# A change to a kernel

A Trainium2 kernel in raw Bass. Each change is traced through the code before it is run; then its result is given, and at the end why.

## The inputs

From the reference program:

~~~python
kernel_name = 'mk_prb_d1_jaxref_r8_3805f0'
~~~

The reference program's inputs, by name, type and shape:

~~~text
L0_attn_x: float32 [16, 512, 128]
L0_attn_Wq: float32 [128, 128]
L0_attn_bq: float32 [128]
L0_attn_Wk: float32 [128, 128]
L0_attn_bk: float32 [128]
L0_attn_Wv: float32 [128, 128]
L0_attn_bv: float32 [128]
L0_attn_Wo: float32 [128, 128]
L0_attn_bo: float32 [128]
L0_ffn_wqkv: float32 [2, 128, 1536]
L0_ffn_q_scale: float32 [2, 64]
L0_ffn_k_scale: float32 [2, 64]
L0_ffn_wo: float32 [2, 512, 128]
L0_ffn_ln_g: float32 [2, 128]
L0_ffn_ln_b: float32 [2, 128]
L0_ffn_w1: float32 [2, 128, 682]
L0_ffn_b1: float32 [2, 682]
L0_ffn_w2: float32 [2, 341, 128]
L0_ffn_b2: float32 [2, 128]
~~~

## The kernel

This version passes the check below. Parts that the changes do not touch are left out, as marked.

~~~python
from contextlib import ExitStack
import concourse.bass as bass
from concourse import mybir
ALU = mybir.AluOpType
ACT = mybir.ActivationFunctionType
AX_X = mybir.AxisListType.X
F32 = mybir.dt.float32
F32R = mybir.dt.float32r
BF16 = mybir.dt.bfloat16
P = 128
B, S, E = 16, 512, 128
NB = S // P
H, D = 16, 8
DEPTH, LH, LD, WIN = 2, 8, 64, 64
INNER = LH * LD
NPAIR = LH // 2
NW = S // WIN
HW = NW // 2
HID = 341
HT = 3
QK_SCALE = 8.0
EPS = 1e-5
TINY = 1e-24
MASKED = -2.0 ** 124
RING = 8
SCALE = float(D) ** -0.5
PERIOD = 12
NU = 2 * DEPTH
EARLY = 12
def schedule():
    at = []
    for u in range(NU):
        unit = []
        for b in range(NB):
            unit += [(2 * b - 1, 6, ("project", u, b)), (2 * b, 5, ("rope", u, b)), (2 * b + 1, 4, ("qk_t", u, b))]
        for d in range(8):
            unit += [(d + 2, 3, ("scores", u, d)), (d + 3, 0, ("scale", u, d)), (d + 4, 2, ("probs_t", u, d)), (d + 6, 1, ("values", u, d))]
        unit += [(-2, 8, ("shift", u)), (14, 4, ("out_local", u)), (15, 7, ("center", u)), (16, 7, ("variance", u)),
                 (17, 7, ("spread", u)), (18, 7, ("up", u, 0)), (18, 7, ("up", u, 1)), (18, 7, ("up", u, 2)), (20, 4, ("down", u))]
        if u >= NU - 2:
            unit += [(14, 8, ("load_again", u % 2)), (18, 9, ("attn_t", u % 2)),
                     (21, 7, ("attn_out", u % 2)), (22, 7, ("final", u % 2))]
        at += [(slot + PERIOD * u, rank, step) for slot, rank, step in unit]
    for c in range(2):
        o = PERIOD * c
        at += [(o - 12, 8, ("load", c)), (o - 8, 8, ("norm_x", c)), (24 + 2 * o, 9, ("attn_load", c))]
        for b in range(NB):
            at += [(o + (-5, -4, -3, -1)[b], 7, ("qkv_full", c, b)), (2 * o + 6 * b, 9, ("scores_full", c, b)),
                   (2 * o + 6 * b + 3, 9, ("values_full", c, b))]
    at.sort(key=lambda e: e[:2])
    early = [step for slot, _, step in at if slot < EARLY]
    once = sorted([(slot + PERIOD * NU * (slot < EARLY), rank, step) for slot, rank, step in at], key=lambda e: e[:2])
    return early, [step for _, _, step in once]
def taker(step, k):
    kind = step[0]
    if kind in ("norm_x", "project", "center", "attn_t", "scores"):
        return "act"
    if kind in ("qk_t", "up"):
        return ("act", "dve")[k]
    if kind == "probs_t":
        return ("act", "dve")[step[2] % 2]
    if kind == "values":
        return ("dve", "act")[step[2] % 2]
    return "dve"
BANKS = {"norm_x": 1, "qkv_full": 1, "project": 3, "qk_t": 2, "scores": 1, "probs_t": 1, "values": 1, "out_local": 1,
         "center": 1, "variance": 1, "spread": 1, "up": 2, "down": 1, "attn_t": 1, "attn_out": 1, "final": 1}
PREPS = 8 + 4 * DEPTH
class Segment:
    def __init__(self, steps):
        self.steps = steps
        self.place = {step: n for n, step in enumerate(steps)}
        self.fills = [(step, k) for step in steps for k in range(BANKS.get(step[0], 0))]
        self.number = {fill: n for n, fill in enumerate(self.fills)}
        while len(self.fills) % RING:
            self.fills.append(self.fills[-RING])
BEFORE, PASS = [Segment(steps) for steps in schedule()]
class Signal:
    def __init__(self, sem, events, unit=1, ahead=0):
        self.sem, self.unit, self.ahead, self.number, self.total = sem, unit, ahead, {}, {}
        for segment in (BEFORE, PASS):
            n, number = 0, {}
            for step in segment.steps:
                if events(step):
                    number[step] = n
                    n += events(step)
            self.number[segment], self.total[segment] = number, unit * n
        self.first, self.per = ahead + self.total[BEFORE], self.total[PASS]
class Count:
    def __init__(self, segment, eng=None, i=None, signals=()):
        self.segment, self.base, self.step = segment, {}, None
        for signal in signals:
            if signal.per not in self.base:
                count = eng.alloc_register(f"{str(eng.engine).split('.')[-1]}_passes_times_{signal.per}")
                eng.reg_alu(count, i, signal.per, ALU.mult)
                self.base[signal.per] = eng.snap(count)
    def __call__(self, signal, step, m=1):
        place = self.segment.place
        if self.segment is BEFORE:
            if step not in place or place[step] > place[self.step]:
                assert signal.ahead > 0, (self.step, step)
                return signal.ahead
            return signal.ahead + signal.unit * (signal.number[BEFORE][step] + m)
        n = signal.first + signal.unit * (signal.number[PASS][step] + m)
        if place[step] > place[self.step]:
            n -= signal.per
        assert n > 0, (self.step, step)
        return self.base[signal.per] + n
def back(step, n, per_unit):
    kind, u, b = step
    u, b = divmod((u * per_unit + b - n) % (NU * per_unit), per_unit)
    return kind, u, b
def full_before(step, n):
    c, b = divmod((step[1] * NB + step[2] - n) % (2 * NB), NB)
    return "values_full", c, b
def build(nc, t, out):
    with ExitStack() as ctx:
        def sb(name, shape, dt=F32):
            return ctx.enter_context(nc.sbuf_tensor("sb_" + name, shape, dt))
        signals = []
        def signal(name, kinds, events=1, unit=1, ahead=0):
            count = events if callable(events) else (lambda step: events)
            s = Signal(ctx.enter_context(nc.semaphore(name)), lambda step: count(step) if step[0] in kinds else 0, unit, ahead)
            signals.append(s)
            return s
# ... lines 125 to 144 left out
        qkvf = sb("qkvf", [P, 2, NB, 3, H, D])
        pr = sb("pr", [P, H * H * D])
        sf, ef = sb("sf", [P, H, H]), sb("ef", [P, H, H])
        nmf, sumf, rf = sb("nmf", [P, H]), sb("sumf", [P, H]), sb("rf", [P, H])
        of, ofs = sb("of", [P, H, D]), sb("ofs", [P, 2, H, D])
# ... lines 150 to 159 left out
        pT = sb("pT", [P, 2, HW, P])
        oTl = sb("oTl", [P, NPAIR, S])
# ... lines 162 to 170 left out
        ring = [ctx.enter_context(nc.psum_tensor(f"ring{k}", [P, S], F32)) for k in range(RING)]
        scratch = nc.dram_tensor("heads_scratch", (H, S, D), F32, kind="Internal").ap()
        s_w = ctx.enter_context(nc.semaphore("weights_loaded"))
        s_set = ctx.enter_context(nc.semaphore("memory_set"))
        s_prep = ctx.enter_context(nc.semaphore("weights_split"))
        s_va = ctx.enter_context(nc.semaphore("constants_set"))
# ... lines 177 to 179 left out
        s_stats = signal("stats_done", ("norm_x",), 4)
        s_rstd = signal("rstd_done", ("norm_x",))
        s_xn = signal("xn_done", ("norm_x",))
        s_xh = signal("x_high_done", ("norm_x",))
        s_xl = signal("x_low_done", ("norm_x",))
        s_fs = signal("full_scores_steps", ("scores_full",), 4)
        s_exp = signal("full_exponentials", ("scores_full",))
        s_fv = signal("full_values_steps", ("values_full",), 5, ahead=1)
        s_heads = [signal(f"heads_stored_{k}", ("values_full",), lambda step, k=k: step[2] % 2 == k, unit=16, ahead=16) for k in range(2)]
        s_orow = signal("heads_loaded", ("attn_load",), unit=16, ahead=32)
# ... lines 190 to 201 left out
        s_hs = signal("h_shifted", ("out_local",))
        s_sq2 = signal("centred_squares", ("center",))
        s_rs = signal("mlp_rstd", ("variance",))
        s_diag = signal("rstd_diagonals", ("variance",))
        s_tn = signal("mlp_norm_steps", ("spread",), 2)
        s_mh = signal("mlp_high", ("spread",))
        filled = signal("ring_filled", BANKS, lambda step: BANKS[step[0]])
        taken_by = {who: signal(f"{who}_took_bank", BANKS, lambda step, who=who: sum(taker(step, k) == who for k in range(BANKS[step[0]])))
                    for who in ("act", "dve")}
        for s in (filled, *taken_by.values()):
            s.ahead = s.per
            s.first += s.per
        def bank(count, step, k=0):
            return ring[count.segment.number[step, k] % RING]
        def took(step, k=0):
            return taken_by[taker(step, k)].sem
        def taken(count, step, k=0):
            who = taker(step, k)
            return count(taken_by[who], step, sum(taker(step, q) == who for q in range(k + 1)))
        def user_before(count, step, k=0):
            return count.segment.fills[(count.segment.number[step, k] - RING) % len(count.segment.fills)]
        def took_before(count, step, k=0):
            return took(*user_before(count, step, k))
        def free(count, step, k=0):
            return taken(count, *user_before(count, step, k))
# ... lines 227 to 253 left out
                loads.append((scale_rows[:, l, 1, k, 0:32], row[:, 32:64].to_broadcast([P, 32])))
                loads.append((scale_rows[:, l, 1, k, 32:64], row[:, 0:32].to_broadcast([P, 32])))
        LOADS = len(loads)
        def local_out(count, step, copy):
            _, u, d = step
            b, pair = d // 2, 2 * (d % 2)
            ps = bank(count, step)[:, :].rearrange("p (a w h i) -> p a w h i", a=2, w=2, h=2)
            dst = oTl[:, pair:pair + 2, b * P:(b + 1) * P].rearrange("p a (w i) -> p a w i", w=2)
            copy(dst[0:64], ps[0:64, :, :, 0, :])
            copy(dst[64:128], ps[64:128, :, :, 1, :]).then_inc(took(step), 1)
        def all_done(eng):
            for s in signals:
                if s.first > s.ahead:
                    eng.wait_ge(s.sem, s.first)
        block = ctx.enter_context(nc.Block())
        @block.sync
        def _(sp):
            sp.wait_ge(s_set, 3)
            for dst, src in loads:
                sp.dma_start(dst, src, allow_slow_non_contiguous=True).then_inc(s_w, 16)
            def run(count, this, following):
                for step in count.segment.steps:
                    kind, count.step = step[0], step
                    if kind == "load":
                        c = step[1]
                        sp.wait_ge(filled.sem, count(filled, ("norm_x", c)))
                        sp.dma_start(xt[:, c, :, :], x_pairs[following, c:c + 1].rearrange("j c p n e -> p (j c n) e")).then_inc(s_x[c].sem, 16)
                    if kind == "load_again":
                        c = step[1]
                        sp.wait_ge(s_store.sem, count(s_store, ("final", 1 - c)))
                        sp.dma_start(ob[:, :, :], x_pairs[this, c:c + 1].rearrange("j c p n e -> p (j c n) e")).then_inc(s_xr.sem, 16)
                    if kind == "values_full":
                        _, c, b = step
                        sp.wait_ge(s_fv.sem, count(s_fv, step, 5))
                        sp.dma_start(scratch.rearrange("h t d -> t h d")[b * P:(b + 1) * P], ofs[:, b % 2, :, :]).then_inc(s_heads[b % 2].sem, 16)
                    if kind == "project":
                        _, u, b = step
                        sp.wait_ge(took(step, 2), taken(count, step, 2))
                        sp.dma_start(vs[64:128, b, :], v[0:64, b, :]).then_inc(s_vs[b].sem, 16)
                        if b + 1 < NB:
                            sp.wait_ge(filled.sem, count(filled, ("values", (u - 1) % NU, 2 * b + 3)))
                            sp.dma_start(vs[0:64, b + 1, :], v[64:128, b, :]).then_inc(s_vs[b + 1].sem, 16)
                    if kind == "final":
                        c = step[1]
                        sp.wait_ge(took(step), taken(count, step))
                        sp.dma_start(out_pairs[this, c:c + 1].rearrange("j c p n e -> p (j c n) e"), ob[:, :, :]).then_inc(s_store.sem, 16)
# ... lines 300 to 313 left out
        def _(pool):
# ... lines 315 to 319 left out
            def run(count):
                for step in count.segment.steps:
                    kind, count.step = step[0], step
                    if kind == "norm_x":
                        pool.wait_ge(s_stats.sem, count(s_stats, step, 4))
                        nc.gpsimd.tensor_tensor(rs4[:], ve4[:], half[:], ALU.pow).then_inc(s_rstd.sem, 1)
                    if kind == "rope":
                        _, u, b = step
                        q = qk[:, b % 2, :]
                        qh3 = q.rearrange("p (h d) -> p h d", d=LD)
                        pool.wait_ge(s_rot.sem, count(s_rot, step))
                        nc.gpsimd.tensor_tensor(q, q, t2[:], ALU.add).then_inc(s_rope.sem, 1)
                        pool.wait_ge(s_ssq.sem, count(s_ssq, step, 2))
                        nc.gpsimd.tensor_tensor(rn[:], ssq[:, 1, :], half[:, 0:1].to_broadcast([P, 16]), ALU.pow).then_inc(s_rope.sem, 1)
                        pool.wait_ge(s_rope.sem, count(s_rope, step, 2))
                        nc.gpsimd.tensor_tensor(qh3, qh3, rn[:, :, None].to_broadcast([P, 16, LD]), ALU.mult).then_inc(s_rope.sem, 1)
                    if kind == "scale":
                        d = step[2]
                        pool.wait_ge(s_rl.sem, count(s_rl, step))
                        pb = pl[:, d % 2, :, :]
                        nc.gpsimd.tensor_tensor(pb, pb, rl[:, d % 2, :, None].to_broadcast([P, HW, P]), ALU.mult).then_inc(s_pl.sem, 1)
                    if kind == "variance":
                        pool.wait_ge(took(step), taken(count, step))
                        nc.gpsimd.tensor_tensor(rsq[:], veps[:], half[:], ALU.pow).then_inc(s_rs.sem, 1)
            pool.wait_ge(s_va, 5)
            run(Count(BEFORE))
            all_done(pool)
# ... lines 347 to 349 left out
        def _(act):
            def copy(dst, src):
                return nc.scalar.activation(dst, src, ACT.Copy)
            def run(count):
                for step in count.segment.steps:
                    kind, count.step = step[0], step
                    if kind == "norm_x":
                        c = step[1]
                        act.wait_ge(filled.sem, count(filled, step))
                        copy(xT[c][:], bank(count, step)[:]).then_inc(took(step), 1)
                        act.wait_ge(took(step), taken(count, step))
                        act.wait_ge(filled.sem, count(filled, ("qkv_full", 1 - c, NB - 1)))
                        copy(xh[:], xT[c][:]).then_inc(s_xh.sem, 1)
                    if kind == "shift":
                        u = step[1]
                        src = xT[u % 2]
                        if u < 2:
                            act.wait_ge(took(("norm_x", u)), taken(count, ("norm_x", u)))
                        else:
                            act.wait_ge(took(("down", u - 2)), taken(count, ("down", u - 2)))
                        act.wait_ge(filled.sem, count(filled, ("project", (u - 1) % NU, NB - 1), 3))
                        copy(hh[0:64, :], src[0:64, :])
                        copy(hh[64:128, 1:S], src[64:128, 0:S - 1]).then_inc(s_hh.sem, 1)
                    if kind == "project":
                        _, u, b = step
                        for k in range(2):
                            act.wait_ge(filled.sem, count(filled, step, k + 1))
                            if k == 0:
                                act.wait_ge(filled.sem, count(filled, ("qk_t",) + back(step, 2, NB)[1:], 2))
                            copy(qk[:, b % 2, k * 512:(k + 1) * 512], bank(count, step, k)[:]).then_inc(took(step, k), 1)
                        act.wait_ge(filled.sem, count(filled, step, 3))
                        act.wait_ge(filled.sem, count(filled, ("values", (u - 1) % NU, min(2 * b + 3, 7))))
                        copy(v[:, b, :], bank(count, step, 2)[:]).then_inc(took(step, 2), 1)
                        act.wait_ge(took(step, 1), taken(count, step, 1))
                        act.wait_ge(s_ssq.sem, count(s_ssq, ("rope",) + back(step, 1, NB)[1:], 1))
                        nc.scalar.activation(sq[:], qk[:, b % 2, :], ACT.Square).then_inc(s_sq.sem, 1)
                    if kind == "qk_t":
# ... lines 387 to 389 left out
                        before = back(step, 2, NB)
                        act.wait_ge(filled.sem, count(filled, ("scores", before[1], 2 * before[2] + 1)))
                        copy(qbd[0:64, b % 2, :, :, 0, :], ps[0:64])
                        copy(qbd[64:128, b % 2, :, :, 1, :], ps[64:128]).then_inc(took(step, 0), 1)
                    if kind == "scores":
                        d = step[2]
                        act.wait_ge(s_nml.sem, count(s_nml, step))
                        act.wait_ge(filled.sem, count(filled, ("probs_t",) + back(step, 2, 8)[1:]))
                        for k in range(HW):
                            last = nc.scalar.activation(pl[:, d % 2, k, :], bank(count, step)[:, k * P:(k + 1) * P], ACT.Exp,
                                                        bias=nml[:, d % 2, k:k + 1], accum_out=suml[:, d % 2, k:k + 1])
                        last.then_inc(took(step), 1)
                    if kind == "probs_t" and taker(step, 0) == "act":
                        act.wait_ge(filled.sem, count(filled, step))
                        act.wait_ge(filled.sem, count(filled, ("values",) + back(step, 2, 8)[1:]))
                        copy(pT[:, 0, :, :], bank(count, step)[:, :].rearrange("p (a b) -> p a b", a=HW)).then_inc(took(step), 1)
                    if kind == "values" and taker(step, 0) == "act":
                        act.wait_ge(filled.sem, count(filled, step))
                        local_out(count, step, copy)
                    if kind == "out_local":
                        act.wait_ge(took(step), taken(count, step))
                        copy(hs[0:64, :], x2[0:64, :])
                        copy(hs[64:128, 1:S], x2[64:128, 0:S - 1]).then_inc(s_hs.sem, 1)
                    if kind == "center":
                        act.wait_ge(filled.sem, count(filled, step))
                        copy(hc[:], bank(count, step)[:]).then_inc(took(step), 1)
                        act.wait_ge(took(step), taken(count, step))
                        nc.scalar.activation(sq2[:], hc[:], ACT.Square).then_inc(s_sq2.sem, 1)
                    if kind == "spread":
                        act.wait_ge(s_tn.sem, count(s_tn, step, 1))
                        copy(mh[:], hc[:]).then_inc(s_mh.sem, 1)
                    if kind == "up":
                        _, u, c = step
                        act.wait_ge(filled.sem, count(filled, step, 1))
                        if c > 0:
                            act.wait_ge(took(("up", u, c - 1), 1), taken(count, ("up", u, c - 1), 1))
                        nc.scalar.activation(gate[:], bank(count, step, 0)[:], ACT.Gelu, bias=b1[:, u // 2, 1, c:c + 1]).then_inc(took(step, 0), 1)
                    if kind == "scores_full":
                        act.wait_ge(s_fs.sem, count(s_fs, step, 4))
                        nc.scalar.activation(ef[:, :, :], sf[:, :, :], ACT.Exp, scale=SCALE).then_inc(s_exp.sem, 1)
                    if kind == "attn_load":
                        c = step[1]
                        for k in range(2):
                            act.wait_ge(s_heads[k].sem, count(s_heads[k], ("values_full", c, NB - 2 + k)))
                        act.wait_ge(filled.sem, count(filled, ("attn_t", 1 - c)))
                        act.dma_start(orow[:, :, :], scratch.rearrange("h (a t) d -> (h a) (t d)", t=E // D)
                                     .rearrange("(n p) e -> p n e", p=P)).then_inc(s_orow.sem, 16)
# ... lines 437 to 446 left out
        def _(dve):
# ... lines 448 to 478 left out
            def copy(dst, src):
                return nc.vector.tensor_copy(dst, src)
            def run(count):
                for step in count.segment.steps:
                    kind, count.step = step[0], step
                    if kind == "norm_x":
                        c = step[1]
                        x = xt[:, c, :, :]
                        dve.wait_ge(s_x[c].sem, count(s_x[c], ("load", c)))
# ... lines 488 to 497 left out
                        nc.vector.tensor_tensor(mv[:, 1, :], mv[:, 1, :], mv[:, 1, :], ALU.mult)
                        nc.vector.tensor_scalar(mv[:, 2, :], mv[:, 2, :], 1.0 / E, EPS, ALU.mult, ALU.add).then_inc(s_stats.sem, 1)
                        dve.wait_ge(s_stats.sem, count(s_stats, step, 3))
                        nc.vector.scalar_tensor_tensor(ve4[:], mv[:, 1, :], 0.25, mv[:, 2, :], ALU.mult, ALU.add).then_inc(s_stats.sem, 1)
                        dve.wait_ge(s_rstd.sem, count(s_rstd, step))
                        for b in range(NB):
                            last = nc.vector.tensor_scalar(x[:, b, :], x[:, b, :], mean[:, b:b + 1], rs4[:, b:b + 1],
                                                           ALU.subtract, ALU.mult)
                        last.then_inc(s_xn.sem, 1)
                        dve.wait_ge(s_xh.sem, count(s_xh, step))
                        nc.vector.tensor_tensor(xl[:], xT[c][:], xh[:].bitcast(F32), ALU.subtract).then_inc(s_xl.sem, 1)
                    if kind == "shift":
                        src = xT[step[1] % 2]
# ... lines 511 to 514 left out
                    if kind == "qkv_full":
                        _, c, b = step
                        dve.wait_ge(filled.sem, count(filled, step))
                        dve.wait_ge(s_fv.sem, count(s_fv, ("values_full", c, b), 5))
                        nc.vector.tensor_tensor(qkvf[:, c, b, :, :, :].rearrange("p k h d -> p (k h d)"), bank(count, step)[:, 0:3 * E],
                                                bias3[:], ALU.add).then_inc(took(step), 1)
                    if kind == "scores_full":
                        _, c, b = step
                        pr4 = pr[:].rearrange("p (q k d) -> p q k d", q=H, k=H)
                        q, k = (qkvf[:, c, b, n, :, :] for n in range(2))
                        dve.wait_ge(took(("qkv_full", c, b)), taken(count, ("qkv_full", c, b)))
                        dve.wait_ge(s_fv.sem, count(s_fv, full_before(step, 1), 5))
                        nc.vector.tensor_tensor(pr4, q[:, :, None, :].to_broadcast([P, H, H, D]), k[:, None, :, :].to_broadcast([P, H, H, D]),
                                                ALU.mult).then_inc(s_fs.sem, 1)
                        dve.wait_ge(s_fs.sem, count(s_fs, step, 1))
                        nc.vector.reduce_sum(sf[:, :, :], pr4, AX_X).then_inc(s_fs.sem, 1)
                        dve.wait_ge(s_fs.sem, count(s_fs, step, 2))
                        nc.vector.tensor_reduce(nmf[:], sf[:, :, :], AX_X, ALU.max, negate=True).then_inc(s_fs.sem, 1)
                        dve.wait_ge(s_fs.sem, count(s_fs, step, 3))
                        nc.vector.tensor_tensor(sf[:, :, :], sf[:, :, :], nmf[:, :, None].to_broadcast([P, H, H]), ALU.add).then_inc(s_fs.sem, 1)
                    if kind == "values_full":
                        _, c, b = step
                        pr4 = pr[:].rearrange("p (q d k) -> p q d k", q=H, d=D)
                        vt = qkvf[:, c, b, 2, :, :].rearrange("p k d -> p d k")
                        dve.wait_ge(s_exp.sem, count(s_exp, ("scores_full", c, b)))
                        nc.vector.tensor_tensor(pr4, ef[:, :, None, :].to_broadcast([P, H, D, H]), vt[:, None, :, :].to_broadcast([P, H, D, H]),
                                                ALU.mult).then_inc(s_fv.sem, 1)
                        nc.vector.reduce_sum(sumf[:], ef[:, :, :], AX_X).then_inc(s_fv.sem, 1)
                        dve.wait_ge(s_fv.sem, count(s_fv, step, 2))
                        nc.vector.reduce_sum(of[:, :, :], pr4, AX_X).then_inc(s_fv.sem, 1)
                        nc.vector.reciprocal(rf[:], sumf[:]).then_inc(s_fv.sem, 1)
                        dve.wait_ge(s_fv.sem, count(s_fv, step, 4))
                        if b == 0:
                            dve.wait_ge(s_orow.sem, count(s_orow, ("attn_load", 1 - c)))
                        dve.wait_ge(s_heads[b % 2].sem, count(s_heads[b % 2], full_before(step, 2)))
                        nc.vector.tensor_tensor(ofs[:, b % 2, :, :], of[:, :, :], rf[:, :, None].to_broadcast([P, H, D]), ALU.mult).then_inc(s_fv.sem, 1)
                    if kind == "rope":
# ... lines 552 to 555 left out
                        dve.wait_ge(s_sq.sem, count(s_sq, ("project", u, b)))
# ... lines 557 to 573 left out
                    if kind == "scores":
                        d = step[2]
                        dve.wait_ge(filled.sem, count(filled, step))
                        nc.vector.tensor_reduce(nml[:, d % 2, :], bank(count, step)[:, :].rearrange("p (a b) -> p a b", a=HW), AX_X,
                                                ALU.max, negate=True).then_inc(s_nml.sem, 1)
                    if kind == "scale":
                        _, u, d = step
                        dve.wait_ge(s_pl.sem, count(s_pl, back(step, 2, 8)))
                        dve.wait_ge(took(("scores", u, d)), taken(count, ("scores", u, d)))
                        nc.vector.reciprocal(rl[:, d % 2, :], suml[:, d % 2, :]).then_inc(s_rl.sem, 1)
                    if kind == "probs_t" and taker(step, 0) == "dve":
                        dve.wait_ge(filled.sem, count(filled, step))
                        dve.wait_ge(filled.sem, count(filled, ("values",) + back(step, 2, 8)[1:]))
                        copy(pT[:, 1, :, :], bank(count, step)[:, :].rearrange("p (a b) -> p a b", a=HW)).then_inc(took(step), 1)
                    if kind == "values" and taker(step, 0) == "dve":
                        dve.wait_ge(filled.sem, count(filled, step))
                        local_out(count, step, copy)
                    if kind == "out_local":
                        u = step[1]
                        dve.wait_ge(filled.sem, count(filled, step))
                        nc.vector.memset(hs[64:128, 0:1], 0.0)
                        nc.vector.tensor_tensor(x2[:], bank(count, step)[:], xT[u % 2][:], ALU.add).then_inc(took(step), 1)
                    if kind == "variance":
                        dve.wait_ge(filled.sem, count(filled, step))
                        nc.vector.tensor_scalar(veps[:], bank(count, step)[:, 0:NB], EPS, None, ALU.add).then_inc(took(step), 1)
                        dve.wait_ge(s_rs.sem, count(s_rs, step))
                        for b in range(NB):
                            last = nc.vector.tensor_scalar(rs[:, b * P:(b + 1) * P], ident[:], rsq[:, b:b + 1], None, ALU.mult)
                        last.then_inc(s_diag.sem, 1)
                    if kind == "spread":
                        l = step[1] // 2
                        dve.wait_ge(filled.sem, count(filled, step))
                        nc.vector.tensor_tensor(hc[:], hc[:], bank(count, step)[:], ALU.mult).then_inc(took(step), 1)
                        dve.wait_ge(took(step), taken(count, step))
                        nc.vector.tensor_scalar(hc[:], hc[:], lng[:, l:l + 1], lnb[:, l:l + 1], ALU.mult, ALU.add).then_inc(s_tn.sem, 1)
                        dve.wait_ge(s_mh.sem, count(s_mh, step))
                        nc.vector.tensor_tensor(ml[:], hc[:], mh[:].bitcast(F32), ALU.subtract).then_inc(s_tn.sem, 1)
# ... lines 611 to 629 left out
                        dve.wait_ge(s_xr.sem, count(s_xr, ("load_again", step[1])))
# ... lines 631 to 637 left out
        def _(pe):
            mm = nc.tensor.matmul
            def parts3(dst, ah, al, bh, bl):
                mm(dst, ah, bh, start=True, stop=False)
                mm(dst, ah, bl, start=False, stop=False)
                return mm(dst, al, bh, start=False, stop=True)
            def run(count):
                def claim(step, k=0):
                    return took_before(count, step, k), free(count, step, k)
                for step in count.segment.steps:
                    kind, count.step = step[0], step
                    ps = bank(count, step) if kind in BANKS else None
                    if kind == "norm_x":
                        c = step[1]
                        pe.wait_ge(*claim(step))
                        pe.wait_ge(s_xn.sem, count(s_xn, step))
                        for b in range(NB):
                            last = nc.tensor.transpose(ps[:, b * P:(b + 1) * P], xt[:, c, b, :], ident[:])
                        last.then_inc(filled.sem, 1)
                    if kind == "qkv_full":
                        _, c, b = step
                        pe.wait_ge(*claim(step))
                        pe.wait_ge(s_xl.sem, count(s_xl, ("norm_x", c)))
                        o = slice(b * P, (b + 1) * P)
                        parts3(ps[:, 0:3 * E], xh[:, o], xl[:, o], w3h[:], w3l[:]).then_inc(filled.sem, 1)
                    if kind == "project":
                        _, u, b = step
                        pe.wait_ge(s_hl.sem, count(s_hl, ("shift", u)))
                        c = slice(b * P, (b + 1) * P)
                        for k in range(3):
                            o = slice(k * INNER, (k + 1) * INNER)
                            pe.wait_ge(*claim(step, k))
                            parts3(bank(count, step, k)[:], hh[:, c], hl[:, c], wqh[:, u // 2, o], wql[:, u // 2, o]).then_inc(filled.sem, 1)
                    if kind == "qk_t":
                        _, u, b = step
                        pe.wait_ge(s_rope.sem, count(s_rope, ("rope", u, b), 3))
# ... lines 674 to 693 left out
                        pe.wait_ge(s_pl.sem, count(s_pl, ("scale", u, d)))
# ... lines 695 to 703 left out
                            pe.wait_ge(s_vs[b].sem, count(s_vs[b], ("project", u, b)))
# ... lines 705 to 718 left out
                    if kind == "center":
                        pe.wait_ge(s_hs.sem, count(s_hs, ("out_local", step[1])))
                        pe.wait_ge(*claim(step))
                        mm(ps[:], centre[:], hs[:], start=True, stop=True).then_inc(filled.sem, 1)
                    if kind == "variance":
                        pe.wait_ge(s_sq2.sem, count(s_sq2, ("center", step[1])))
                        pe.wait_ge(*claim(step))
                        for b in range(NB):
                            last = mm(ps[:, b:b + 1], sq2[:, b * P:(b + 1) * P], mean_of[:], start=True, stop=True)
                        last.then_inc(filled.sem, 1)
                    if kind == "spread":
                        pe.wait_ge(s_diag.sem, count(s_diag, ("variance", step[1])))
                        pe.wait_ge(*claim(step))
                        mm(ps[:], ones[:], rs[:], start=True, stop=True).then_inc(filled.sem, 1)
                    if kind == "up":
                        _, u, c = step
                        if c == 0:
                            pe.wait_ge(s_tn.sem, count(s_tn, ("spread", u), 2))
                        for k in range(2):
                            o = slice(c * P, (c + 1) * P)
                            pe.wait_ge(*claim(step, k))
                            parts3(bank(count, step, k)[:], wuh[:, u // 2, 1 - k, o], wul[:, u // 2, 1 - k, o], mh[:], ml[:]).then_inc(filled.sem, 1)
                    if kind == "down":
                        u = step[1]
# ... lines 743 to 748 left out
                        pe.wait_ge(s_orow.sem, count(s_orow, ("attn_load", step[1])))
# ... lines 750 to 781 left out
    scale = base[None, :] ** ((pos - f(S // 2)) / f(WIN // 2))[:, None]
    scale = np.concatenate([scale, scale], axis=-1).astype(f)
    sign = np.where(np.arange(LD) < LD // 2, f(-1.0), f(1.0))
    cos, sin = np.cos(freqs), np.sin(freqs) * sign
    rope = np.stack([cos * scale * f(QK_SCALE), cos / scale, sin * scale * f(QK_SCALE), sin / scale])
# ... lines 787 to 791 left out
def kernel(**inputs):
# ... lines 793 to 805 left out
    t = {k: nc.dram_tensor(k, a.shape, mybir.dt.from_np(a.dtype), kind="ExternalInput").ap() for k, a in arrays.items()}
    out = nc.dram_tensor("out", (B, S, E), F32, kind="ExternalOutput").ap()
# ... lines 808 to 811 left out
~~~

## The check

Each version is built for the chip and then run in the instruction-level simulator with its race detector on. The run must end, and the outputs must be finite and agree with the reference within bounds. A version can fail by a data race, a semaphore race, a deadlock, NaN or inf, wrong values, a read of memory that it has not written, or a refusal by the build. The simulator fills memory that was never written with NaN and refuses most reads of bytes that still belong to an earlier tile.

## Change 1, to the kernel above

~~~diff
--- before.py
+++ after.py
@@ -27,42 +27,39 @@
 PERIOD = 12
 NU = 2 * DEPTH
 EARLY = 12
-def schedule():
+UNIT_SLOTS = {
+    "shift": (-3.2,),
+    "project": (-2.4, -0.4, 1.6, 3.6), "rope": (-1.5, 0.5, 2.5, 4.5), "qk_t": (1.4, 3.4, 5.4, 7.4),
+    "scores": (2.3, 3.3, 4.3, 5.3, 6.3, 7.3, 8.3, 9.3), "scale": (3.0, 4.0, 5.0, 6.0, 7.0, 8.0, 9.0, 10.0),
+    "probs_t": (4.2, 5.2, 6.2, 7.2, 8.2, 9.2, 10.2, 11.2), "values": (6.1, 7.1, 8.1, 9.1, 10.1, 11.1, 12.1, 13.1),
+    "out_local": (14.4,), "center": (15.7,), "variance": (16.1,), "diagonal": (16.8,), "spread": (17.7,),
+    "up": (18.7, 18.71, 18.72), "down": (19.4,),
+}
+FIRST_SLOTS = {"load": (-12.0,), "norm_x": (-8.0,), "norm_t": (-5.2,), "qkv_full": (-4.3, -2.3, -1.3, -0.3)}
+FULL_SLOTS = {"product_full": (0.0, 6.0, 12.0, 18.0), "scores_full": (0.9, 6.9, 12.9, 18.9), "exp_full": (1.9, 7.9, 13.9, 19.9), "values_full": (3.9, 9.9, 15.9, 21.9)}
+LAST_SLOTS = {"load_again": (14.8,), "attn_load": (0.85,), "attn_t": (18.9,), "attn_out": (21.7,), "final": (22.7,)}
+def slots():
     at = []
     for u in range(NU):
-        unit = []
-        for b in range(NB):
-            unit += [(2 * b - 1, 6, ("project", u, b)), (2 * b, 5, ("rope", u, b)), (2 * b + 1, 4, ("qk_t", u, b))]
-        for d in range(8):
-            unit += [(d + 2, 3, ("scores", u, d)), (d + 3, 0, ("scale", u, d)), (d + 4, 2, ("probs_t", u, d)), (d + 6, 1, ("values", u, d))]
-        unit += [(-2, 8, ("shift", u)), (14, 4, ("out_local", u)), (15, 7, ("center", u)), (16, 7, ("variance", u)),
-                 (17, 7, ("spread", u)), (18, 7, ("up", u, 0)), (18, 7, ("up", u, 1)), (18, 7, ("up", u, 2)), (20, 4, ("down", u))]
-        if u >= NU - 2:
-            unit += [(14, 8, ("load_again", u % 2)), (18, 9, ("attn_t", u % 2)),
-                     (21, 7, ("attn_out", u % 2)), (22, 7, ("final", u % 2))]
-        at += [(slot + PERIOD * u, rank, step) for slot, rank, step in unit]
+        at += [(PERIOD * u + slot, (kind, u, n)) for kind, all_n in UNIT_SLOTS.items() for n, slot in enumerate(all_n)]
     for c in range(2):
-        o = PERIOD * c
-        at += [(o - 12, 8, ("load", c)), (o - 8, 8, ("norm_x", c)), (24 + 2 * o, 9, ("attn_load", c))]
-        for b in range(NB):
-            at += [(o + (-5, -4, -3, -1)[b], 7, ("qkv_full", c, b)), (2 * o + 6 * b, 9, ("scores_full", c, b)),
-                   (2 * o + 6 * b + 3, 9, ("values_full", c, b))]
-    at.sort(key=lambda e: e[:2])
-    early = [step for slot, _, step in at if slot < EARLY]
-    once = sorted([(slot + PERIOD * NU * (slot < EARLY), rank, step) for slot, rank, step in at], key=lambda e: e[:2])
-    return early, [step for _, _, step in once]
+        for table, start in ((FIRST_SLOTS, PERIOD * c), (FULL_SLOTS, 2 * PERIOD * c), (LAST_SLOTS, PERIOD * (NU - 2 + c))):
+            at += [(start + slot, (kind, c, n)) for kind, all_n in table.items() for n, slot in enumerate(all_n)]
+    single = {kind for table in (UNIT_SLOTS, FIRST_SLOTS, LAST_SLOTS) for kind, all_n in table.items() if len(all_n) == 1}
+    return [(slot, step[:2] if step[0] in single else step) for slot, step in at]
+def schedule():
+    at = slots()
+    before = sorted((slot, step) for slot, step in at if slot < EARLY)
+    a_pass = sorted((slot + PERIOD * NU * (slot < EARLY), step) for slot, step in at)
+    return [step for _, step in before], [step for _, step in a_pass]
 def taker(step, k):
     kind = step[0]
-    if kind in ("norm_x", "project", "center", "attn_t", "scores"):
+    if kind in ("norm_t", "project", "center", "attn_t", "scores", "probs_t", "values"):
         return "act"
     if kind in ("qk_t", "up"):
         return ("act", "dve")[k]
-    if kind == "probs_t":
-        return ("act", "dve")[step[2] % 2]
-    if kind == "values":
-        return ("dve", "act")[step[2] % 2]
     return "dve"
-BANKS = {"norm_x": 1, "qkv_full": 1, "project": 3, "qk_t": 2, "scores": 1, "probs_t": 1, "values": 1, "out_local": 1,
+BANKS = {"norm_t": 1, "qkv_full": 1, "project": 3, "qk_t": 2, "scores": 1, "probs_t": 1, "values": 1, "out_local": 1,
          "center": 1, "variance": 1, "spread": 1, "up": 2, "down": 1, "attn_t": 1, "attn_out": 1, "final": 1}
 PREPS = 8 + 4 * DEPTH
 class Segment:
@@ -180,10 +177,11 @@
         s_stats = signal("stats_done", ("norm_x",), 4)
         s_rstd = signal("rstd_done", ("norm_x",))
         s_xn = signal("xn_done", ("norm_x",))
-        s_xh = signal("x_high_done", ("norm_x",))
-        s_xl = signal("x_low_done", ("norm_x",))
-        s_fs = signal("full_scores_steps", ("scores_full",), 4)
-        s_exp = signal("full_exponentials", ("scores_full",))
+        s_xh = signal("x_high_done", ("norm_t",))
+        s_xl = signal("x_low_done", ("norm_t",))
+        s_fp = signal("full_products", ("product_full",))
+        s_fs = signal("full_scores_steps", ("scores_full",), 3)
+        s_exp = signal("full_exponentials", ("exp_full",), ahead=16)
         s_fv = signal("full_values_steps", ("values_full",), 5, ahead=1)
         s_heads = [signal(f"heads_stored_{k}", ("values_full",), lambda step, k=k: step[2] % 2 == k, unit=16, ahead=16) for k in range(2)]
         s_orow = signal("heads_loaded", ("attn_load",), unit=16, ahead=32)
@@ -202,7 +200,7 @@
         s_hs = signal("h_shifted", ("out_local",))
         s_sq2 = signal("centred_squares", ("center",))
         s_rs = signal("mlp_rstd", ("variance",))
-        s_diag = signal("rstd_diagonals", ("variance",))
+        s_diag = signal("rstd_diagonals", ("diagonal",))
         s_tn = signal("mlp_norm_steps", ("spread",), 2)
         s_mh = signal("mlp_high", ("spread",))
         filled = signal("ring_filled", BANKS, lambda step: BANKS[step[0]])
@@ -254,13 +252,6 @@
                 loads.append((scale_rows[:, l, 1, k, 0:32], row[:, 32:64].to_broadcast([P, 32])))
                 loads.append((scale_rows[:, l, 1, k, 32:64], row[:, 0:32].to_broadcast([P, 32])))
         LOADS = len(loads)
-        def local_out(count, step, copy):
-            _, u, d = step
-            b, pair = d // 2, 2 * (d % 2)
-            ps = bank(count, step)[:, :].rearrange("p (a w h i) -> p a w h i", a=2, w=2, h=2)
-            dst = oTl[:, pair:pair + 2, b * P:(b + 1) * P].rearrange("p a (w i) -> p a w i", w=2)
-            copy(dst[0:64], ps[0:64, :, :, 0, :])
-            copy(dst[64:128], ps[64:128, :, :, 1, :]).then_inc(took(step), 1)
         def all_done(eng):
             for s in signals:
                 if s.first > s.ahead:
@@ -276,7 +267,7 @@
                     kind, count.step = step[0], step
                     if kind == "load":
                         c = step[1]
-                        sp.wait_ge(filled.sem, count(filled, ("norm_x", c)))
+                        sp.wait_ge(filled.sem, count(filled, ("norm_t", c)))
                         sp.dma_start(xt[:, c, :, :], x_pairs[following, c:c + 1].rearrange("j c p n e -> p (j c n) e")).then_inc(s_x[c].sem, 16)
                     if kind == "load_again":
                         c = step[1]
@@ -333,6 +324,13 @@
                         nc.gpsimd.tensor_tensor(rn[:], ssq[:, 1, :], half[:, 0:1].to_broadcast([P, 16]), ALU.pow).then_inc(s_rope.sem, 1)
                         pool.wait_ge(s_rope.sem, count(s_rope, step, 2))
                         nc.gpsimd.tensor_tensor(qh3, qh3, rn[:, :, None].to_broadcast([P, 16, LD]), ALU.mult).then_inc(s_rope.sem, 1)
+                    if kind == "product_full":
+                        _, c, b = step
+                        q, k = (qkvf[:, c, b, n, :, :] for n in range(2))
+                        pool.wait_ge(took(("qkv_full", c, b)), taken(count, ("qkv_full", c, b)))
+                        pool.wait_ge(s_fv.sem, count(s_fv, full_before(step, 1), 5))
+                        nc.gpsimd.tensor_tensor(pr[:].rearrange("p (q k d) -> p q k d", q=H, k=H), q[:, :, None, :].to_broadcast([P, H, H, D]),
+                                                k[:, None, :, :].to_broadcast([P, H, H, D]), ALU.mult).then_inc(s_fp.sem, 1)
                     if kind == "scale":
                         d = step[2]
                         pool.wait_ge(s_rl.sem, count(s_rl, step))
@@ -353,7 +351,7 @@
             def run(count):
                 for step in count.segment.steps:
                     kind, count.step = step[0], step
-                    if kind == "norm_x":
+                    if kind == "norm_t":
                         c = step[1]
                         act.wait_ge(filled.sem, count(filled, step))
                         copy(xT[c][:], bank(count, step)[:]).then_inc(took(step), 1)
@@ -364,7 +362,7 @@
                         u = step[1]
                         src = xT[u % 2]
                         if u < 2:
-                            act.wait_ge(took(("norm_x", u)), taken(count, ("norm_x", u)))
+                            act.wait_ge(took(("norm_t", u)), taken(count, ("norm_t", u)))
                         else:
                             act.wait_ge(took(("down", u - 2)), taken(count, ("down", u - 2)))
                         act.wait_ge(filled.sem, count(filled, ("project", (u - 1) % NU, NB - 1), 3))
@@ -399,13 +397,18 @@
                             last = nc.scalar.activation(pl[:, d % 2, k, :], bank(count, step)[:, k * P:(k + 1) * P], ACT.Exp,
                                                         bias=nml[:, d % 2, k:k + 1], accum_out=suml[:, d % 2, k:k + 1])
                         last.then_inc(took(step), 1)
-                    if kind == "probs_t" and taker(step, 0) == "act":
+                    if kind == "probs_t":
                         act.wait_ge(filled.sem, count(filled, step))
                         act.wait_ge(filled.sem, count(filled, ("values",) + back(step, 2, 8)[1:]))
-                        copy(pT[:, 0, :, :], bank(count, step)[:, :].rearrange("p (a b) -> p a b", a=HW)).then_inc(took(step), 1)
-                    if kind == "values" and taker(step, 0) == "act":
+                        copy(pT[:, step[2] % 2, :, :], bank(count, step)[:, :].rearrange("p (a b) -> p a b", a=HW)).then_inc(took(step), 1)
+                    if kind == "values":
                         act.wait_ge(filled.sem, count(filled, step))
-                        local_out(count, step, copy)
+                        _, u, d = step
+                        b, pair = d // 2, 2 * (d % 2)
+                        ps = bank(count, step)[:, :].rearrange("p (a w h i) -> p a w h i", a=2, w=2, h=2)
+                        dst = oTl[:, pair:pair + 2, b * P:(b + 1) * P].rearrange("p a (w i) -> p a w i", w=2)
+                        copy(dst[0:64], ps[0:64, :, :, 0, :])
+                        copy(dst[64:128], ps[64:128, :, :, 1, :]).then_inc(took(step), 1)
                     if kind == "out_local":
                         act.wait_ge(took(step), taken(count, step))
                         copy(hs[0:64, :], x2[0:64, :])
@@ -424,8 +427,8 @@
                         if c > 0:
                             act.wait_ge(took(("up", u, c - 1), 1), taken(count, ("up", u, c - 1), 1))
                         nc.scalar.activation(gate[:], bank(count, step, 0)[:], ACT.Gelu, bias=b1[:, u // 2, 1, c:c + 1]).then_inc(took(step, 0), 1)
-                    if kind == "scores_full":
-                        act.wait_ge(s_fs.sem, count(s_fs, step, 4))
+                    if kind == "exp_full":
+                        act.wait_ge(s_fs.sem, count(s_fs, ("scores_full",) + step[1:], 3))
                         nc.scalar.activation(ef[:, :, :], sf[:, :, :], ACT.Exp, scale=SCALE).then_inc(s_exp.sem, 1)
                     if kind == "attn_load":
                         c = step[1]
@@ -504,6 +507,8 @@
                             last = nc.vector.tensor_scalar(x[:, b, :], x[:, b, :], mean[:, b:b + 1], rs4[:, b:b + 1],
                                                            ALU.subtract, ALU.mult)
                         last.then_inc(s_xn.sem, 1)
+                    if kind == "norm_t":
+                        c = step[1]
                         dve.wait_ge(s_xh.sem, count(s_xh, step))
                         nc.vector.tensor_tensor(xl[:], xT[c][:], xh[:].bitcast(F32), ALU.subtract).then_inc(s_xl.sem, 1)
                     if kind == "shift":
@@ -520,23 +525,17 @@
                                                 bias3[:], ALU.add).then_inc(took(step), 1)
                     if kind == "scores_full":
                         _, c, b = step
-                        pr4 = pr[:].rearrange("p (q k d) -> p q k d", q=H, k=H)
-                        q, k = (qkvf[:, c, b, n, :, :] for n in range(2))
-                        dve.wait_ge(took(("qkv_full", c, b)), taken(count, ("qkv_full", c, b)))
-                        dve.wait_ge(s_fv.sem, count(s_fv, full_before(step, 1), 5))
-                        nc.vector.tensor_tensor(pr4, q[:, :, None, :].to_broadcast([P, H, H, D]), k[:, None, :, :].to_broadcast([P, H, H, D]),
-                                                ALU.mult).then_inc(s_fs.sem, 1)
+                        dve.wait_ge(s_fp.sem, count(s_fp, ("product_full", c, b)))
+                        nc.vector.reduce_sum(sf[:, :, :], pr[:].rearrange("p (q k d) -> p q k d", q=H, k=H), AX_X).then_inc(s_fs.sem, 1)
                         dve.wait_ge(s_fs.sem, count(s_fs, step, 1))
-                        nc.vector.reduce_sum(sf[:, :, :], pr4, AX_X).then_inc(s_fs.sem, 1)
+                        nc.vector.tensor_reduce(nmf[:], sf[:, :, :], AX_X, ALU.max, negate=True).then_inc(s_fs.sem, 1)
                         dve.wait_ge(s_fs.sem, count(s_fs, step, 2))
-                        nc.vector.tensor_reduce(nmf[:], sf[:, :, :], AX_X, ALU.max, negate=True).then_inc(s_fs.sem, 1)
-                        dve.wait_ge(s_fs.sem, count(s_fs, step, 3))
                         nc.vector.tensor_tensor(sf[:, :, :], sf[:, :, :], nmf[:, :, None].to_broadcast([P, H, H]), ALU.add).then_inc(s_fs.sem, 1)
                     if kind == "values_full":
                         _, c, b = step
                         pr4 = pr[:].rearrange("p (q d k) -> p q d k", q=H, d=D)
                         vt = qkvf[:, c, b, 2, :, :].rearrange("p k d -> p d k")
-                        dve.wait_ge(s_exp.sem, count(s_exp, ("scores_full", c, b)))
+                        dve.wait_ge(s_exp.sem, count(s_exp, ("exp_full", c, b)))
                         nc.vector.tensor_tensor(pr4, ef[:, :, None, :].to_broadcast([P, H, D, H]), vt[:, None, :, :].to_broadcast([P, H, D, H]),
                                                 ALU.mult).then_inc(s_fv.sem, 1)
                         nc.vector.reduce_sum(sumf[:], ef[:, :, :], AX_X).then_inc(s_fv.sem, 1)
@@ -581,13 +580,6 @@
                         dve.wait_ge(s_pl.sem, count(s_pl, back(step, 2, 8)))
                         dve.wait_ge(took(("scores", u, d)), taken(count, ("scores", u, d)))
                         nc.vector.reciprocal(rl[:, d % 2, :], suml[:, d % 2, :]).then_inc(s_rl.sem, 1)
-                    if kind == "probs_t" and taker(step, 0) == "dve":
-                        dve.wait_ge(filled.sem, count(filled, step))
-                        dve.wait_ge(filled.sem, count(filled, ("values",) + back(step, 2, 8)[1:]))
-                        copy(pT[:, 1, :, :], bank(count, step)[:, :].rearrange("p (a b) -> p a b", a=HW)).then_inc(took(step), 1)
-                    if kind == "values" and taker(step, 0) == "dve":
-                        dve.wait_ge(filled.sem, count(filled, step))
-                        local_out(count, step, copy)
                     if kind == "out_local":
                         u = step[1]
                         dve.wait_ge(filled.sem, count(filled, step))
@@ -596,7 +588,8 @@
                     if kind == "variance":
                         dve.wait_ge(filled.sem, count(filled, step))
                         nc.vector.tensor_scalar(veps[:], bank(count, step)[:, 0:NB], EPS, None, ALU.add).then_inc(took(step), 1)
-                        dve.wait_ge(s_rs.sem, count(s_rs, step))
+                    if kind == "diagonal":
+                        dve.wait_ge(s_rs.sem, count(s_rs, ("variance", step[1])))
                         for b in range(NB):
                             last = nc.vector.tensor_scalar(rs[:, b * P:(b + 1) * P], ident[:], rsq[:, b:b + 1], None, ALU.mult)
                         last.then_inc(s_diag.sem, 1)
@@ -647,17 +640,17 @@
                 for step in count.segment.steps:
                     kind, count.step = step[0], step
                     ps = bank(count, step) if kind in BANKS else None
-                    if kind == "norm_x":
+                    if kind == "norm_t":
                         c = step[1]
                         pe.wait_ge(*claim(step))
-                        pe.wait_ge(s_xn.sem, count(s_xn, step))
+                        pe.wait_ge(s_xn.sem, count(s_xn, ("norm_x", c)))
                         for b in range(NB):
                             last = nc.tensor.transpose(ps[:, b * P:(b + 1) * P], xt[:, c, b, :], ident[:])
                         last.then_inc(filled.sem, 1)
                     if kind == "qkv_full":
                         _, c, b = step
                         pe.wait_ge(*claim(step))
-                        pe.wait_ge(s_xl.sem, count(s_xl, ("norm_x", c)))
+                        pe.wait_ge(s_xl.sem, count(s_xl, ("norm_t", c)))
                         o = slice(b * P, (b + 1) * P)
                         parts3(ps[:, 0:3 * E], xh[:, o], xl[:, o], w3h[:], w3l[:]).then_inc(filled.sem, 1)
                     if kind == "project":
@@ -727,7 +720,7 @@
                             last = mm(ps[:, b:b + 1], sq2[:, b * P:(b + 1) * P], mean_of[:], start=True, stop=True)
                         last.then_inc(filled.sem, 1)
                     if kind == "spread":
-                        pe.wait_ge(s_diag.sem, count(s_diag, ("variance", step[1])))
+                        pe.wait_ge(s_diag.sem, count(s_diag, ("diagonal", step[1])))
                         pe.wait_ge(*claim(step))
                         mm(ps[:], ones[:], rs[:], start=True, stop=True).then_inc(filled.sem, 1)
                     if kind == "up":
~~~

### Trace

1. Hunks in order.
 - `schedule()` becomes slot tables. `norm_x` splits into `norm_x` and `norm_t`; `product_full`, `exp_full` and `diagonal` are new steps.
 - `taker`: `probs_t` and `values` always go to act. `BANKS`: `norm_t` replaces `norm_x`.
 - Signals: `s_xh` and `s_xl` move to `norm_t`; `s_fp` is new; `s_fs` has 3 events instead of 4; `s_exp` is on `exp_full` with `ahead=16`; `s_diag` is on `diagonal`.
 - `local_out` is inlined on act. SP's `load` waits on `norm_t`. Pool gains the product into `pr`. Act: `norm_t`, `shift`, `probs_t`, `values`, `exp_full`. DVE: `norm_t`, `scores_full`, `values_full`, `diagonal`, with its `probs_t` and `values` branches removed. PE: `norm_t`, `qkv_full`, `spread`.

2. Schedule. Every engine walks one list. A wait on an earlier step of that list is met by induction; a wait on a later one means the previous pass. Early means slot < 12. Of the full attention, blocks (0,0) and (0,1) are early: products 0.0 and 6.0, scores 0.9 and 6.9, exp 1.9 and 7.9, values 3.9 and 9.9. Product (0,2) at 12.0 is not early. Neither block straddles the cut. `single` strips n, giving `("shift", u)`, `("attn_t", c)` and so on, as the consumers expect.

3. Do the reuse waits still point at the intended round?
 - scores(d) at d+2.3 waits for probs_t(d-2) at d+2.2, which is earlier.
 - probs_t(d) at d+4.2 waits for values(d-2) at d+4.1, also earlier.
 - qk_t(b) at 2b+1.4 waits for scores(2b-3) at 2b-0.7.
 - project(b) at 2b-2.4 waits for qk_t(b-2) at 2b-2.6 and for values(u-1, 2b+3) at 2b-2.9. For b=2, values 7 is at 1.1 against 1.6.
 - shift(u) at -3.2 waits for down(u-2) at -4.6, or norm_t at -5.2.
 All these pairs keep their order.

4. Ring banks. Is a bank released too early after the taker change? `took`, `taken` and `free` all derive from `taker`, so counts follow. Each fill is taken within its own step. DVE reads the scores bank first and `s_nml` gates act, whose `last.then_inc(took(step), 1)` is the release. The different bank numbering at the change from BEFORE to PASS is covered by `all_done`.

5. norm_t. Act overwrites `xT[c]` at 42.8 (c=0) in a pass; DVE's out_local(2) reads it at 38.4. DVE's norm_x at 40 follows that read on a strict FIFO, `s_xn` gates PE, and PE's fill gates act. For c=1 the slots are 54.8, 50.4 and 52. `xh` and `xl` reuse is held by `count(filled, ("qkv_full", 1 - c, NB - 1))` and then `s_xh`. SP's load at 36 waits for the previous norm_t. What down(2) writes is left out (lines 611 to 629); the old order also put norm_x (40) before down(2) (44).

6. Pool product. `pr`, `qkvf` and `to_broadcast` operands are SBUF, with at most three free dims and an fp32 mult. The Trainium skill bars GpSimd from PSUM, which this avoids, and the passing kernel already runs fp32 mults with `to_broadcast` operands on Pool, so this is legal. The q and k data are gated by `took(("qkv_full", c, b))`. The reuse of `pr` is gated by `s_fv` event 5 of the preceding block, which follows event 4 and thus the reduce of `pr`. For (0,2) in the first pass the value is 1+10+40-40 = 11, exactly the BEFORE total plus ahead. DVE reads `pr` after `s_fp`. Ordered.

7. `sf`, `nmf`, `ef`. scores_full emits 3 `s_fs` events, declared as 3, and `exp_full` waits for event 3. The next write of `sf` sits behind `s_fp`, then `s_fv`, then `s_exp`. `ef` is rewritten only after values_full event 5. No race.

8. diagonal. `rsq` comes from Pool via `s_rs` of `("variance", u)`. PE spread waits for `("diagonal", u)`. DVE executes diagonal(u) before variance(u+1), so Pool cannot overwrite `rsq` early.

9. `values` on act. `oTl` is rewritten at values(u+1, 0), slot 18.1, after PE's fill, and PE has passed out_local (14.4). PE's own waits there are left out, though the helpers adapt to the taker. attn_load(0) at 24.85 follows values_full(0,3) at 21.9; attn_load(1) at 48.85 follows 45.9; values_full(1,0) at 27.9 follows attn_load(0).

10. `s_exp` with `ahead=16`. The events are 2 in BEFORE and 8 per pass, so first = 16+2 = 18. The only printed increment is `nc.scalar.activation(ef...).then_inc(s_exp.sem, 1)`. The only printed step wait is DVE's `dve.wait_ge(s_exp.sem, count(s_exp, ("exp_full", c, b)))`. In BEFORE for (0,0), `signal.ahead + signal.unit * (0 + 1)` = 17. Act has given 1 by then. `all_done` asks for 18 where act gives 2.

11. Who supplies the 16? The diff adds no increment of `s_exp`, and before the change `s_exp` had ahead 0 and needed no preset. `PREPS` = 8+4*2 = 16 as well, but those counts belong to `s_prep`. The `ahead` of `s_fv`, `s_heads`, `s_orow`, `filled` and the took signals must be given in left-out setup lines. If that code loops over `signals`, the 16 arrives and every value is merely shifted; if it names semaphores, nothing gives it. The setup lines are partly left out.

12. Does any wait need the margin? `ahead` serves waits on steps absent or later in BEFORE. values_full (3.9) waits for exp_full (1.9), which is present and earlier, and the same holds for every other block. No printed wait uses it, so it only raises thresholds.

13. Consequence without a preset. DVE stops at values_full(0,0) with the semaphore at 1 against 17. `s_fv` then stays at 1, and Pool's product (0,1), which needs 1+5 = 6, never starts. Act's second exp never comes. PE soon stalls at probs_t(0,1), which waits for `s_pl` behind DVE's scale(0,1) at 4.0. That is a standstill on every schedule.

14. Weighing. Schedule order, buffers, event counts and legality close on printed lines. The unmatched item is the threshold 17 with only one printed producer of unit increments. The forecast is a hang at the first values_full, with real doubt because a generic preset may stand in the left-out setup.

Verdict before the run: it deadlocks (chance of passing: 45 in 100).

### Result

The version failed with a data race.

~~~text
RaceCondition: Single-core race (core 0)
READ(heads_scratch) without proper synchronization with prior op WRITE(heads_scratch) that updates heads_stored_0 to 64, but this READ only waited on heads_stored_0 >= 48. Both are SDMA packets (numbered per (queue, engine) ring, over the whole run, in the order their producers registered them): prior is packets on HWDGE queue of SP (qSPDynamicHW) engines 0,1,2,3,4,5,6,7,8,9,10,11,12,13,14,15 (#76 on engine 0); current is packets on HWDGE queue of Activation (qActDynamicHW) engines 0,1,2,3,4,5,6,7,8,9,10,11,12,13,14,15 (#1 on engine 0): different DMA queues, and nothing but a waited semaphore  [cut]
Prior Instruction I-262 :  SP DMACopy wait:S[full_values_steps]>=R[SP_tmp_259] out=[dt.float32@heads_scratch_set:[[8, 128], [4096, 16], [1, 8]]] in=[dt.float32@sb_ofs_set:[[256, 128], [8, 16], [1, 8]]] queue=qSPDynamicHW mode=Copy oob_is_err=True cce_op=AluOpType.bypass single_packet=False ant_dge_precooked=True  update:S[heads_stored_0]+=16
Current Instruction I-1832 : ACT DMACopy wait:S[ring_filled]>=R[Activation_tmp_1829] out=[dt.float32@sb_orow_set:[[512, 128], [128, 4], [1, 128]]] in=[dt.float32@heads_scratch_set:[[128, 128], [16384, 4], [1, 128]]] queue=qActDynamicHW mode=Copy oob_is_err=True cce_op=AluOpType.bypass single_packet=False ant_dge_precooked=True  update:S[heads_loaded]+=16
~~~

## Trying a fix

The message, cut after "nothing but a waited semaphore", has the ACT load of `orow` waiting for `heads_stored_0` at 48 while an SP store to `heads_scratch` raises it to 64. Counts run 16 ahead, 32 after `values_full` (0,0), 48 after (0,2), 64 after (1,0). Load 0 needs 48, and (1,0) waits for load 0, so the reader is `attn_load(1)`. The old slot was `24 + 2 * o`, hence 48; `LAST_SLOTS` starts it at 36, hence 36.85, before (1,2) at 39.9. `count` then subtracts a pass: 32+48-64 = 16. Step 9's 48.85 is wrong. The load also precedes `attn_t(0)` at 42.9, which needs the old `orow`. The repair must restore 24-slot spacing, curing both; `FULL_SLOTS` has it, provided `single` strips its index.

~~~diff
--- before.py
+++ after.py
@@ -37,6 +37,6 @@
 }
 FIRST_SLOTS = {"load": (-12.0,), "norm_x": (-8.0,), "norm_t": (-5.2,), "qkv_full": (-4.3, -2.3, -1.3, -0.3)}
-FULL_SLOTS = {"product_full": (0.0, 6.0, 12.0, 18.0), "scores_full": (0.9, 6.9, 12.9, 18.9), "exp_full": (1.9, 7.9, 13.9, 19.9), "values_full": (3.9, 9.9, 15.9, 21.9)}
-LAST_SLOTS = {"load_again": (14.8,), "attn_load": (0.85,), "attn_t": (18.9,), "attn_out": (21.7,), "final": (22.7,)}
+FULL_SLOTS = {"product_full": (0.0, 6.0, 12.0, 18.0), "scores_full": (0.9, 6.9, 12.9, 18.9), "exp_full": (1.9, 7.9, 13.9, 19.9), "values_full": (3.9, 9.9, 15.9, 21.9), "attn_load": (24.85,)}
+LAST_SLOTS = {"load_again": (14.8,), "attn_t": (18.9,), "attn_out": (21.7,), "final": (22.7,)}
 def slots():
     at = []
@@ -46,5 +46,5 @@
         for table, start in ((FIRST_SLOTS, PERIOD * c), (FULL_SLOTS, 2 * PERIOD * c), (LAST_SLOTS, PERIOD * (NU - 2 + c))):
             at += [(start + slot, (kind, c, n)) for kind, all_n in table.items() for n, slot in enumerate(all_n)]
-    single = {kind for table in (UNIT_SLOTS, FIRST_SLOTS, LAST_SLOTS) for kind, all_n in table.items() if len(all_n) == 1}
+    single = {kind for table in (UNIT_SLOTS, FIRST_SLOTS, FULL_SLOTS, LAST_SLOTS) for kind, all_n in table.items() if len(all_n) == 1}
     return [(slot, step[:2] if step[0] in single else step) for slot, step in at]
 def schedule():
~~~

Load 0 stays at 24.85 and load 1 moves to 48.85: after `values_full` (1,3) at 45.9 and `attn_t(0)` at 42.9, before (0,0) at 51.9 and `attn_t(1)` at 54.9. Its waits then name this pass, 80 for `heads_stored_0` in the first. Event totals and ring order are unchanged, and every wait still points backwards. The run got past the `s_exp` threshold, so its preset likely exists; a second fault in left-out lines remains the main risk. Chance of passing: 88 in 100.

The patched version passed the check.

The run confirms that the patched schedule is free of the reported race; the patched version was not run on a chip. The patch cures the fault and gives up only the early slot 36.85 of the second load. The 48 in the message is what ACT had waited for before load 0; load 1's own wait was only for 16. No run showed the `orow` hazard by itself, and the lines in which `attn_t` reads `orow` are left out. "every wait still points backwards" holds only across passes: `attn_load(0)` still waits for `attn_t(1)` at 54.9, a later step, taken from the previous pass as meant.

## Why change 1 failed

The rule is the place test in `count`: a wait on a step that stands later in the list is taken from the previous pass, with no warning. The Trainium skill's page "DMA: Bandwidth & Descriptors" adds that a DMA which reads what an earlier DMA wrote must be issued only after a wait on that DMA's completion semaphore.

Before the change, the old formula put `attn_load(1)` at 48, behind `values_full(1,3)` at 45 and `attn_t(0)` at 42, so its waits on them named the same pass.

A chip would be harmed: the load can read heads not yet stored. `orow` may also be reloaded before `attn_t(0)` (not run).

The trace in hindsight. Step 9 failed: "attn_load(1) at 48.85 follows 45.9". It used the `FULL_SLOTS` stride of 24 for an entry of `LAST_SLOTS`, although the printed loop pairs that table with `PERIOD * (NU - 2 + c)`. Step 1 never recorded that `attn_load` changed its spacing, and step 2 checked the early cut and `single`, not the order of `attn_load(1)` against its producers. Step 14's claim that the schedule order closes on printed lines is false for the same reason.

Steps 13 and 14 predicted a standstill at the first `values_full`, from the counts of step 10 and the preset that step 11 left open. The run went past it: the racing store brings `heads_stored_0` to 64, several blocks later. The patched version keeps `ahead=16` and passes, so that is no fault. Step 12 was right that no printed wait needs the margin. The recounted slots of steps 3 and 5 and the 11 of step 6 hold.

To carry over. When a schedule is rewritten as tables with different per-index strides, compute every step's slot for every index from its own table's start. Then recheck each wait whose target has changed sides of the waiter, since `count` silently takes a target that stands later in the list from the previous pass and an earlier one from this pass.
